# A change to a kernel

A Trainium2 kernel in Tile. Each change is traced through the code before it is run; then its result is given, and at the end why.

## The inputs

From the reference program:

~~~python
kernel_name = 'mk_gnn_resnorm_d4_gnn_r16_f676d5'
~~~

The reference program's inputs, by name, type and shape:

~~~text
x: float32 [6250, 16]
src: int32 [200000]
dst: int32 [200000]
edge_attr_16: float32 [200000, 16]
edge_weight: float32 [200000]
edge_weight1: float32 [200000, 1]
L1_gnn_W_msg: float32 [16, 256]
L1_gnn_b_msg: float32 [256]
L1_gnn_W_attn: float32 [16, 256]
L1_gnn_b_attn: float32 [256]
L2_gnn_W: float32 [16, 16]
L2_gnn_b: float32 [16]
L3_gnn_eps1: float32 []
L3_gnn_w1a: float32 [16, 16]
L3_gnn_b1a: float32 [16]
L3_gnn_w1b: float32 [16, 16]
L3_gnn_b1b: float32 [16]
L3_gnn_eps2: float32 []
L3_gnn_w2a: float32 [16, 16]
L3_gnn_b2a: float32 [16]
L3_gnn_w2b: float32 [16, 16]
L3_gnn_b2b: float32 [16]
~~~

## The kernel

This version passes the check below.

~~~python
from contextlib import ExitStack
import concourse.bass as bass
import concourse.tile as tile
from concourse import mybir
from concourse.masks import make_identity
from concourse._compat import with_exitstack
F32 = mybir.dt.float32
BF16 = mybir.dt.bfloat16
I32 = mybir.dt.int32
AF = mybir.ActivationFunctionType
OP = mybir.AluOpType
AX = mybir.AxisListType
PSUM = bass.MemoryType.PSUM
DRAM = bass.MemoryType.DRAM
N, E, D = 6250, 200000, 16
P = 125
J = E // P
NJ = N // P
JB = 200
NB = J // JB
K1 = 8
BE = P * K1
NBLK = E // BE
HC = BE // 2
GN = 5
NG = NJ // GN
BIG = 1.0e38
EPS = 1e-5
@with_exitstack
def tile_gnn_resnorm(ctx: ExitStack, tc: tile.TileContext, a: dict, out: bass.AP):
    nc = tc.nc
    consts = ctx.enter_context(tc.tile_pool(name="consts", bufs=1))
    node = ctx.enter_context(tc.tile_pool(name="node", bufs=1))
    dram = ctx.enter_context(tc.tile_pool(name="dram", bufs=1, space=DRAM))
    ident = consts.tile([128, 128], F32, name="ident")
    make_identity(nc, ident)
    eps_t = consts.tile([P, 1], F32, name="eps_t")
    nc.vector.memset(eps_t, EPS)
    src = consts.tile([P, J], I32, name="src")
    nc.sync.dma_start(src, a["src"].rearrange("(p j) -> p j", j=J))
    x_cur = node.tile([P, NJ, D], F32, name="x0")
    nc.sync.dma_start(x_cur, a["x"].rearrange("(p j) f -> p j f", j=NJ))
    def divmod_const(pool, q, r, x, d, w):
        qi = pool.tile([P, w], I32, name="dm_qi")
        t = pool.tile([P, w], F32, name="dm_t")
        qf = pool.tile([P, w], F32, name="dm_q")
        rf = pool.tile([P, w], F32, name="dm_r")
        nc.vector.tensor_scalar(qi, x, 1.0 / d, -(0.5 - 0.5 / d), op0=OP.mult, op1=OP.add)
        nc.vector.tensor_copy(qf, qi)
        nc.vector.scalar_tensor_tensor(rf, qf, -float(d), x, op0=OP.mult, op1=OP.add)
        nc.vector.tensor_scalar(t, rf, 0.0, None, op0=OP.is_lt)
        nc.vector.tensor_sub(qf, qf, t)
        nc.vector.scalar_tensor_tensor(rf, t, float(d), rf, op0=OP.mult, op1=OP.add)
        nc.vector.tensor_scalar(t, rf, float(d), None, op0=OP.is_ge)
        nc.vector.tensor_add(q, qf, t)
        nc.vector.scalar_tensor_tensor(r, t, -float(d), rf, op0=OP.mult, op1=OP.add)
    keep = consts.tile([P, J], F32, name="keep")
    pen = consts.tile([P, J], F32, name="pen")
    pre = consts.tile([P, J], F32, name="pre")
    pen_d = dram.tile([E], F32, name="pen_d")
    pre_d = dram.tile([E, 1], F32, name="pre_d")
    hi = consts.tile([P, J], BF16, name="hi")
    lo = consts.tile([P, J], BF16, name="lo")
    nostart = consts.tile([D + 1, P], F32, name="nostart")
    nostart_pen = consts.tile([D + 1, P], F32, name="nostart_pen")
    idx_end = consts.tile([P, NJ], I32, name="idx_end")
    idx_part = consts.tile([P, NJ], I32, name="idx_part")
    some = consts.tile([P, NJ], F32, name="some")
    none = consts.tile([P, NJ], F32, name="none")
    pre_end = consts.tile([P, NJ, 1], F32, name="pre_end")
    seg = ctx.enter_context(ExitStack())
    sp = seg.enter_context(tc.tile_pool(name="segs", bufs=1))
    pp = seg.enter_context(tc.tile_pool(name="segp", bufs=1, space=PSUM))
    if True:
        dst = sp.tile([P, J + 1], I32, name="dst")
        nc.vector.memset(dst[0:1, 0:1], -1)
        nc.sync.dma_start(dst[0:1, 1:J + 1], a["dst"][0:J].unsqueeze(0))
        nc.sync.dma_start(dst[1:P, :], bass.AP(a["dst"].tensor, a["dst"].offset + J - 1,
                                               [[J, P - 1], [1, J + 1]]))
        nc.vector.tensor_tensor(keep, dst[:, 1:], dst[:, :J], op=OP.is_equal)
        nc.vector.tensor_scalar(pen, keep, -1.0, BIG, op0=OP.add, op1=OP.mult)
        nc.vector.tensor_tensor_scan(pre, keep, keep, 1.0, op0=OP.mult, op1=OP.min)
        nc.sync.dma_start(pen_d.rearrange("(p j) -> p j", j=J), pen)
        nc.sync.dma_start(pre_d.rearrange("(p j) o -> p (j o)", j=J), pre)
        ns = sp.tile([P, D + 1], F32, name="ns")
        nc.vector.tensor_copy(ns, pre[:, J - 1:J].to_broadcast([P, D + 1]))
        ns_ps = pp.tile([D + 1, P], F32, name="ns_ps")
        nc.tensor.transpose(ns_ps, ns, ident[:P, :P])
        nc.vector.tensor_copy(nostart, ns_ps)
        nc.vector.tensor_scalar(nostart_pen, nostart, -1.0, BIG, op0=OP.add, op1=OP.mult)
        W = 400
        for c in range(0, J, W):
            df = sp.tile([P, W], F32, name="df")
            nc.vector.tensor_copy(df, dst[:, 1 + c:1 + c + W])
            divmod_const(sp, hi[:, c:c + W], lo[:, c:c + W], df, NJ, W)
        io = sp.tile([P, P], F32, name="io")
        nc.gpsimd.iota(io, pattern=[[1, P]], base=0, channel_multiplier=0,
                       allow_small_or_imprecise_dtypes=True)
        iob = sp.tile([P, P], BF16, name="iob")
        nc.vector.tensor_copy(iob, io)
        cnt_ps = pp.tile([P, NJ], F32, name="cnt_ps")
        C = 40
        for c in range(0, J, C):
            oh = sp.tile([P, C, P], BF16, name="oh", bufs=2)
            ol = sp.tile([P, C, NJ], BF16, name="ol", bufs=2)
            nc.vector.tensor_tensor(oh, iob.unsqueeze(1).to_broadcast([P, C, P]),
                                    hi[:, c:c + C].unsqueeze(2).to_broadcast([P, C, P]), op=OP.is_equal)
            nc.vector.tensor_tensor(ol, iob[:, :NJ].unsqueeze(1).to_broadcast([P, C, NJ]),
                                    lo[:, c:c + C].unsqueeze(2).to_broadcast([P, C, NJ]), op=OP.is_equal)
            for j in range(C):
                nc.tensor.matmul(cnt_ps, oh[:, j, :], ol[:, j, :], start=(c + j == 0), stop=(c + j == J - 1))
        cnt = sp.tile([P, NJ], F32, name="cnt")
        nc.vector.tensor_copy(cnt, cnt_ps)
        nc.vector.tensor_scalar(some, cnt, 0.0, None, op0=OP.is_gt)
        nc.vector.tensor_scalar(none, cnt, 0.0, None, op0=OP.is_equal)
        run = sp.tile([P, NJ], F32, name="run")
        nc.vector.tensor_tensor_scan(run, cnt, cnt, 0.0, op0=OP.add, op1=OP.bypass)
        upper = sp.tile([P, P], F32, name="upper")
        nc.gpsimd.iota(io, pattern=[[1, P]], base=0, channel_multiplier=-1,
                       allow_small_or_imprecise_dtypes=True)
        nc.vector.tensor_scalar(upper, io, 0.0, None, op0=OP.is_gt)
        off_ps = pp.tile([P, 1], F32, name="off_ps")
        nc.tensor.matmul(off_ps, upper, run[:, NJ - 1:NJ], start=True, stop=True)
        off = sp.tile([P, 1], F32, name="off")
        nc.vector.tensor_copy(off, off_ps)
        end = sp.tile([P, NJ], F32, name="end")
        nc.vector.tensor_scalar(end, run, off, -1.0, op0=OP.add, op1=OP.add)
        nc.vector.tensor_scalar(end, end, 0.0, None, op0=OP.max)
        nc.vector.tensor_copy(idx_end, end)
        pq = sp.tile([P, NJ], F32, name="pq")
        pr = sp.tile([P, NJ], F32, name="pr")
        divmod_const(sp, pq, pr, end, J, NJ)
        nc.vector.tensor_copy(idx_part, pq)
    def gather(dst_ap, table, idx):
        nc.gpsimd.indirect_dma_start(
            out=dst_ap, out_offset=None, in_=table,
            in_offset=bass.IndirectOffsetOnAxis(ap=idx, axis=0))
    def gather_ends(dst_tile, table, idx):
        for j in range(NJ):
            gather(dst_tile[:, j, :], table, idx[:, j:j + 1])
    def layernorm(tmp, dst_ap, y):
        s = tmp.tile([P, NJ], F32, name="ln_s")
        sq = tmp.tile([P, NJ, D], F32, name="ln_sq")
        nc.vector.tensor_reduce(s, y, AX.X, OP.add)
        nc.vector.tensor_scalar(s, s, 1.0 / D, None, op0=OP.mult)
        nc.vector.tensor_sub(y, y, s.unsqueeze(2).to_broadcast([P, NJ, D]))
        nc.vector.tensor_mul(sq, y, y)
        nc.vector.tensor_reduce(s, sq, AX.X, OP.add)
        nc.scalar.activation(s, s, AF.Sqrt, bias=eps_t, scale=1.0 / D)
        nc.vector.reciprocal(s, s)
        nc.vector.tensor_mul(dst_ap, y, s.unsqueeze(2).to_broadcast([P, NJ, D]))
    def edge_scan(tag, table, F, message, is_max):
        rows_d = dram.tile([E, F], F32, name=f"rows_{tag}")
        carry_d = dram.tile([P, F], F32, name=f"carry_{tag}")
        rows_v = rows_d.rearrange("(p j) f -> p j f", j=J)
        with tc.tile_pool(name=f"es_{tag}", bufs=3) as ep, \
                tc.tile_pool(name=f"ec_{tag}", bufs=1) as cp, \
                tc.tile_pool(name=f"eps_{tag}", bufs=1, space=PSUM) as pp:
            prev = None
            for b in range(NB):
                xb = ep.tile([P, JB, F], F32, name="xb")
                for j in range(JB):
                    gather(xb[:, j, :], table, src[:, b * JB + j:b * JB + j + 1])
                message(xb, b)
                sc = ep.tile([P, JB, F], F32, name="sc", bufs=2)
                for f in range(F):
                    if is_max:
                        init = -BIG if prev is None else prev[:, JB - 1, f:f + 1]
                        nc.vector.tensor_tensor_scan(sc[:, :, f], pen[:, b * JB:(b + 1) * JB], xb[:, :, f],
                                                     init, op0=OP.add, op1=OP.max)
                    else:
                        init = 0.0 if prev is None else prev[:, JB - 1, f:f + 1]
                        nc.vector.tensor_tensor_scan(sc[:, :, f], keep[:, b * JB:(b + 1) * JB], xb[:, :, f],
                                                     init, op0=OP.mult, op1=OP.add)
                nc.sync.dma_start(rows_v[:, b * JB:(b + 1) * JB, :], sc)
                prev = sc
            tails_ps = pp.tile([F, P], F32, name="tails_ps")
            tl = cp.tile([P, F], F32, name="tl")
            nc.vector.tensor_copy(tl, prev[:, JB - 1, :])
            nc.tensor.transpose(tails_ps, tl, ident[:P, :P])
            tails = cp.tile([F, P], F32, name="tails")
            nc.vector.tensor_copy(tails, tails_ps)
            car = cp.tile([F, P + 1], F32, name="car")
            nc.vector.memset(car[:, 0:1], -BIG if is_max else 0.0)
            if is_max:
                nc.vector.tensor_tensor_scan(car[:, 1:], nostart_pen[:F], tails, -BIG, op0=OP.add, op1=OP.max)
            else:
                nc.vector.tensor_tensor_scan(car[:, 1:], nostart[:F], tails, 0.0, op0=OP.mult, op1=OP.add)
            car_ps = pp.tile([P, F], F32, name="car_ps")
            nc.tensor.transpose(car_ps, car[:, :P], ident[:F, :F])
            carry = cp.tile([P, F], F32, name="carry")
            nc.vector.tensor_copy(carry, car_ps)
            nc.sync.dma_start(carry_d, carry)
        return rows_d, carry_d
    def at_nodes(tmp, rows_d, carry_d, F, is_max):
        y = tmp.tile([P, NJ, F], F32, name="an_y")
        c = tmp.tile([P, NJ, F], F32, name="an_c")
        gather_ends(y, rows_d, idx_end)
        gather_ends(c, carry_d, idx_part)
        if is_max:
            pe = tmp.tile([P, NJ], F32, name="an_pe")
            nc.vector.tensor_scalar(pe, pre_end.rearrange("p j o -> p (j o)"), -1.0, BIG, op0=OP.add, op1=OP.mult)
            nc.vector.tensor_add(c, c, pe.unsqueeze(2).to_broadcast([P, NJ, F]))
            nc.vector.tensor_max(y, y, c)
        else:
            nc.vector.tensor_mul(c, c, pre_end.to_broadcast([P, NJ, F]))
            nc.vector.tensor_add(y, y, c)
        nc.vector.tensor_mul(y, y, some.unsqueeze(2).to_broadcast([P, NJ, F]))
        return y
    def new_table(t_sb, F, tag):
        t = dram.tile([N, F], F32, name=f"table_{tag}")
        nc.sync.dma_start(t.rearrange("(p j) f -> p j f", j=NJ), t_sb)
        return t
    with tc.tile_pool(name="l0", bufs=1) as lp:
        ew = lp.tile([P, J], F32, name="ew")
        nc.sync.dma_start(ew, a["edge_weight"].rearrange("(p j) -> p j", j=J))
        def tanh_message(xb, b):
            nc.vector.tensor_mul(xb, xb, ew[:, b * JB:(b + 1) * JB].unsqueeze(2).to_broadcast([P, JB, D]))
            nc.scalar.activation(xb, xb, AF.Tanh)
        rows, carry = edge_scan("l0", a["x"], D, tanh_message, False)
        gather_ends(pre_end, pre_d, idx_end)
        y = at_nodes(lp, rows, carry, D, False)
        nc.vector.tensor_add(y, y, x_cur)
        x1 = node.tile([P, NJ, D], F32, name="x1")
        layernorm(lp, x1, y)
        x_cur = x1
    seg.close()
    t1 = new_table(x_cur, D, "x1")
    rows1 = dram.tile([E, D], F32, name="rows_l1")
    with tc.tile_pool(name="l1c", bufs=1) as cp, tc.tile_pool(name="l1i", bufs=3) as ip, \
            tc.tile_pool(name="l1w", bufs=3) as wp, \
            tc.tile_pool(name="l1tr", bufs=2, space=PSUM) as ptr, \
            tc.tile_pool(name="l1mm", bufs=5, space=PSUM) as pmm, \
            tc.tile_pool(name="l1o", bufs=1, space=PSUM) as po:
        src1 = cp.tile([P, NBLK, K1], I32, name="src1")
        nc.sync.dma_start(src1, a["src"].rearrange("(b p k) -> p b k", p=P, k=K1))
        w_m = cp.tile([D, 256], F32, name="w_m")
        w_a = cp.tile([D, 256], F32, name="w_a")
        b_m = cp.tile([128, 2, 1], F32, name="b_m")
        b_a = cp.tile([128, 2, 1], F32, name="b_a")
        nc.sync.dma_start(w_m, a["L1_gnn_W_msg"])
        nc.sync.dma_start(w_a, a["L1_gnn_W_attn"])
        for h in range(2):
            nc.sync.dma_start(b_m[:, h, :], a["L1_gnn_b_msg"][h * 128:(h + 1) * 128].unsqueeze(1))
            nc.sync.dma_start(b_a[:, h, :], a["L1_gnn_b_attn"][h * 128:(h + 1) * 128].unsqueeze(1))
        spread = cp.tile([D, D, D], F32, name="spread")
        nc.vector.tensor_copy(spread, ident[:D, :D].unsqueeze(2).to_broadcast([D, D, D]))
        spread = spread.rearrange("i a o -> i (a o)")
        gath = cp.tile([128, D], F32, name="gath")
        nc.vector.tensor_reduce(gath, ident.rearrange("m (a o) -> m o a", o=D), AX.X, OP.add)
        def load(b):
            e0 = b * BE
            hg = ip.tile([P, K1, D], F32, name="hg", bufs=4)
            for k in range(K1):
                gather(hg[:, k, :], t1, src1[:, b, k:k + 1])
            ef = ip.tile([P, K1, D], F32, name="ef", bufs=4)
            nc.sync.dma_start(ef, a["edge_attr_16"][e0:e0 + BE, :].rearrange("(p k) f -> p k f", k=K1))
            pn = ip.tile([128, BE], F32, name="pn", bufs=4)
            nc.sync.dma_start(pn, pen_d[e0:e0 + BE].partition_broadcast(128))
            return hg, ef, pn
        def turn(hg, ef, pn):
            hT = ip.tile([D, BE], F32, name="hT", bufs=2)
            fT = ip.tile([D, BE], F32, name="fT", bufs=2)
            for g, T in ((hg, hT), (ef, fT)):
                Tv = T.rearrange("f (p k) -> f k p", k=K1)
                for s in range(2):
                    tr = ptr.tile([D, K1 // 2, P], F32, name="tr")
                    for k in range(K1 // 2):
                        nc.tensor.transpose(tr[:, k, :], g[:, s * (K1 // 2) + k, :], ident[:P, :P])
                    nc.scalar.copy(Tv[:, s * (K1 // 2):(s + 1) * (K1 // 2), :], tr)
            return hT, fT, pn
        def widen(h, hT, fT, pn):
            hb = wp.tile([128, BE], F32, name="hb")
            for s in range(2):
                cs = slice(s * HC, (s + 1) * HC)
                hb_ps = pmm.tile([128, HC], F32, name="mm")
                nc.tensor.matmul(hb_ps, spread[:, h * 128:(h + 1) * 128], hT[:, cs], start=True, stop=True)
                nc.scalar.copy(hb[:, cs], hb_ps)
            return hb
        def front(h, hb, hT, fT, pn, before):
            hs = slice(h * 128, (h + 1) * 128)
            e2 = wp.tile([128, BE + 1], F32, name="e2")
            e1 = wp.tile([128, BE], F32, name="e1")
            for s in range(2):
                cs = slice(s * HC, (s + 1) * HC)
                wa_ps = pmm.tile([128, HC], F32, name="mm")
                nc.tensor.matmul(wa_ps, w_a[:, hs], fT[:, cs], start=True, stop=True)
                nc.vector.scalar_tensor_tensor(e2[:, 1 + s * HC:1 + (s + 1) * HC], wa_ps, b_a[:, h, :],
                                               hb[:, cs], op0=OP.add, op1=OP.mult)
                wm_ps = pmm.tile([128, HC], F32, name="mm")
                nc.tensor.matmul(wm_ps, w_m[:, hs], fT[:, cs], start=True, stop=True)
                nc.vector.scalar_tensor_tensor(e1[:, cs], wm_ps, b_m[:, h, :],
                                               hb[:, cs], op0=OP.add, op1=OP.mult)
            U = wp.tile([128, BE], F32, name="U")
            S = wp.tile([128, BE], F32, name="S")
            T = wp.tile([128, BE], F32, name="T")
            if before is None:
                nc.vector.memset(e2[:, 0:1], 0.0)
                init = 0.0
            else:
                nc.vector.tensor_copy(e2[:, 0:1], before[0][:, BE:BE + 1])
                init = before[1][:, BE - 1:BE]
            nc.vector.tensor_tensor_scan(U, e2[:, :BE], pn, init, op0=OP.max, op1=OP.add)
            nc.vector.tensor_sub(S, e2[:, 1:], U)
            nc.vector.tensor_scalar(T, S, 0.0, None, op0=OP.min)
            nc.vector.tensor_scalar(S, S, 0.0, None, op0=OP.max)
            nc.scalar.activation(T, T, AF.Exp)
            nc.scalar.activation(S, S, AF.Exp, scale=-1.0)
            nc.gpsimd.tensor_mul(e1, e1, T)
            return e2, U, S, T, e1
        def back(S, T, e1, before):
            L = wp.tile([128, BE], F32, name="L")
            A = wp.tile([128, BE], F32, name="A")
            R = wp.tile([128, BE], F32, name="R", bufs=4)
            il, ia = (0.0, 0.0) if before is None else (x[:, BE - 1:BE] for x in before)
            nc.vector.tensor_tensor_scan(L, S, T, il, op0=OP.mult, op1=OP.add)
            nc.vector.tensor_tensor_scan(A, S, e1, ia, op0=OP.mult, op1=OP.add)
            nc.scalar.activation(R, L, AF.Ln)
            nc.scalar.activation(R, R, AF.Exp, scale=-1.0)
            nc.gpsimd.tensor_mul(R, R, A)
            return L, A, R
        def finish(b, q):
            o_ps = po.tile([P, K1, D], F32, name="o_ps")
            for k in range(K1):
                for h in range(2):
                    nc.tensor.matmul(o_ps[:, k, :], q[h].rearrange("m (p k) -> m k p", k=K1)[:, k, :], gath,
                                     start=(h == 0), stop=(h == 1))
            o_sb = ip.tile([P, K1, D], F32, name="o_sb")
            nc.scalar.copy(o_sb, o_ps)
            nc.sync.dma_start(rows1[b * BE:(b + 1) * BE, :].rearrange("(p k) f -> p k f", k=K1), o_sb)
        NU = 2 * NBLK
        loaded = {b: load(b) for b in range(2)}
        turned, wide, fronts, backs = {}, {}, {}, {}
        with tc.manual_schedule():
            nc.scalar.preload_act_table_set("natural_log_exp_and_others")
            turned[0] = turn(*loaded.pop(0))
            wide[0] = widen(0, *turned[0])
            for u in range(NU + 2):
                b, h = divmod(u, 2)
                if u < NU:
                    if h == 0 and b + 2 < NBLK:
                        loaded[b + 2] = load(b + 2)
                    if h == 0 and b + 1 < NBLK:
                        turned[b + 1] = turn(*loaded.pop(b + 1))
                    if u + 1 < NU:
                        wide[u + 1] = widen(1 - h, *turned[(u + 1) // 2])
                    before = fronts.pop(u - 2)[:2] if u >= 2 else None
                    fronts[u] = front(h, wide.pop(u), *turned[b], before)
                    if h == 1:
                        turned.pop(b)
                if 1 <= u <= NU:
                    before = backs[u - 3][:2] if u >= 3 else None
                    backs[u - 1] = back(*fronts[u - 1][2:], before)
                if u >= 3 and h == 1:
                    finish(b - 1, (backs[u - 3][2], backs[u - 2][2]))
                    backs.pop(u - 3)
    with tc.tile_pool(name="l1n", bufs=1) as lp:
        y = lp.tile([P, NJ, D], F32, name="y1")
        gather_ends(y, rows1, idx_end)
        nc.vector.tensor_mul(y, y, some.unsqueeze(2).to_broadcast([P, NJ, D]))
        nc.vector.tensor_add(y, y, x_cur)
        x2 = node.tile([P, NJ, D], F32, name="x2")
        layernorm(lp, x2, y)
        x_cur = x2
    t2 = new_table(x_cur, D, "x2")
    G = GN * D
    def block_diagonal(name):
        t = consts.tile([G, G], F32, name=f"bd_{name}")
        nc.vector.memset(t, 0.0)
        for g in range(GN):
            nc.sync.dma_start(t[g * D:(g + 1) * D, g * D:(g + 1) * D], a[name])
        return t
    def row(name):
        t = consts.tile([P, D], F32, name=f"row_{name}")
        nc.sync.dma_start(t, a[name].partition_broadcast(P))
        return t
    def column(name):
        t = consts.tile([G, 1], F32, name=f"col_{name}")
        for g in range(GN):
            nc.sync.dma_start(t[g * D:(g + 1) * D, :], a[name].unsqueeze(1))
        return t
    w2 = block_diagonal("L2_gnn_Wt")
    b2 = row("L2_gnn_b")
    gin_w = []
    for i in (1, 2):
        ep1 = consts.tile([P, 1], F32, name=f"eps_{i}")
        nc.sync.dma_start(ep1, a[f"L3_gnn_eps{i}"].partition_broadcast(P))
        nc.vector.tensor_scalar(ep1, ep1, 1.0, None, op0=OP.add)
        gin_w.append((ep1, block_diagonal(f"L3_gnn_w{i}a"), column(f"L3_gnn_b{i}a"),
                      block_diagonal(f"L3_gnn_w{i}b"), row(f"L3_gnn_b{i}b")))
    def to_columns(tmp, pp, y):
        yT = tmp.tile([G, NG, P], F32, name="yT")
        for g0 in range(0, NG, 4):
            n = min(4, NG - g0)
            tr = pp.tile([G, 4, P], F32, name="ntr")
            for g in range(n):
                nc.tensor.transpose(tr[:, g, :], y[:, (g0 + g) * GN:(g0 + g + 1) * GN, :].rearrange("p j f -> p (j f)"),
                                    ident[:P, :P])
            nc.vector.tensor_copy(yT[:, g0:g0 + n, :], tr[:, :n, :])
        return yT
    def to_nodes(tmp, pp, yT, w, b):
        o = tmp.tile([P, NJ, D], F32, name="tn_o")
        for g0 in range(0, NG, 5):
            ps = pp.tile([P, 5, G], F32, name="tn_ps")
            for g in range(5):
                nc.tensor.matmul(ps[:, g, :], yT[:, g0 + g, :], w, start=True, stop=True)
            nc.vector.tensor_add(o[:, g0 * GN:(g0 + 5) * GN, :], ps.rearrange("p g (j f) -> p (g j) f", f=D),
                                 b.unsqueeze(1).to_broadcast([P, 5 * GN, D]))
        return o
    x3 = node.tile([P, NJ, D + 1], F32, name="x3")
    with tc.tile_pool(name="l2", bufs=1) as lp, tc.tile_pool(name="l2p", bufs=2, space=PSUM) as pp:
        ew1 = lp.tile([P, J], F32, name="ew1")
        nc.sync.dma_start(ew1, a["edge_weight1"].rearrange("(p j) o -> p (j o)", j=J))
        def scaled_message(xb, b):
            nc.vector.tensor_mul(xb, xb, ew1[:, b * JB:(b + 1) * JB].unsqueeze(2).to_broadcast([P, JB, D]))
        rows, carry = edge_scan("l2", t2, D, scaled_message, True)
        y = at_nodes(lp, rows, carry, D, True)
        o = to_nodes(lp, pp, to_columns(lp, pp, y), w2, b2)
        nc.vector.tensor_add(o, o, x_cur)
        layernorm(lp, x3[:, :, :D], o)
        nc.vector.tensor_copy(x3[:, :, D], none)
    t3 = new_table(x3, D + 1, "x3")
    def gin(tag, table, xt, ws, lp, pp):
        ep1, wa, ba, wb, bb = ws
        rows, carry = edge_scan(tag, table, D + 1, lambda xb, b: None, False)
        agg = at_nodes(lp, rows, carry, D + 1, False)
        bad = lp.tile([P, NJ], F32, name="gin_bad")
        nc.vector.tensor_add(bad, agg[:, :, D], xt[:, :, D])
        nc.vector.tensor_scalar(bad, bad, 0.0, None, op0=OP.is_gt)
        z = lp.tile([P, NJ, D], F32, name="gin_z")
        nc.vector.scalar_tensor_tensor(z, xt[:, :, :D], ep1, agg[:, :, :D], op0=OP.mult, op1=OP.add)
        zT = to_columns(lp, pp, z).rearrange("q g p -> q (g p)")
        uT = lp.tile([G, NG, P], F32, name="uT")
        uTf = uT.rearrange("q g p -> q (g p)")
        for c in range(0, NG * P, 500):
            n = min(500, NG * P - c)
            ps = pp.tile([G, 500], F32, name="gin_ps")
            nc.tensor.matmul(ps[:, :n], wa, zT[:, c:c + n], start=True, stop=True)
            nc.scalar.activation(uTf[:, c:c + n], ps[:, :n], AF.Relu, bias=ba)
        return to_nodes(lp, pp, uT, wb, bb), bad
    h3 = node.tile([P, NJ, D + 1], F32, name="h3")
    with tc.tile_pool(name="l3a", bufs=1) as lp, tc.tile_pool(name="l3ap", bufs=2, space=PSUM) as pp:
        o, bad = gin("l3a", t3, x3, gin_w[0], lp, pp)
        nc.vector.tensor_scalar(h3[:, :, :D], o, 0.0, None, op0=OP.max)
        nc.vector.tensor_copy(h3[:, :, D], bad)
    t4 = new_table(h3, D + 1, "h3")
    with tc.tile_pool(name="l3b", bufs=1) as lp, tc.tile_pool(name="l3bp", bufs=2, space=PSUM) as pp:
        o, bad = gin("l3b", t4, h3, gin_w[1], lp, pp)
        m = lp.tile([P, NJ], F32, name="ls_m")
        ex = lp.tile([P, NJ, D], F32, name="ls_ex")
        nc.vector.tensor_reduce(m, o, AX.X, OP.max)
        nc.vector.tensor_sub(o, o, m.unsqueeze(2).to_broadcast([P, NJ, D]))
        nc.scalar.activation(ex, o, AF.Exp)
        nc.vector.tensor_reduce(m, ex, AX.X, OP.add)
        nc.scalar.activation(m, m, AF.Ln)
        nc.vector.tensor_sub(o, o, m.unsqueeze(2).to_broadcast([P, NJ, D]))
        nc.vector.tensor_add(o, o, x3[:, :, :D])
        res = lp.tile([P, NJ, D], F32, name="res")
        layernorm(lp, res, o)
        nc.vector.tensor_scalar(bad, bad, BIG, BIG, op0=OP.mult, op1=OP.mult)
        nc.vector.tensor_sub(bad, bad, bad)
        nc.vector.tensor_add(res, res, bad.unsqueeze(2).to_broadcast([P, NJ, D]))
        nc.sync.dma_start(out.rearrange("(p j) f -> p j f", j=NJ), res)
_INS = ['x', 'src', 'dst', 'edge_attr_16', 'edge_weight', 'edge_weight1',
        'L1_gnn_W_msg', 'L1_gnn_b_msg', 'L1_gnn_W_attn', 'L1_gnn_b_attn', 'L2_gnn_W', 'L2_gnn_b',
        'L3_gnn_eps1', 'L3_gnn_w1a', 'L3_gnn_b1a', 'L3_gnn_w1b', 'L3_gnn_b1b',
        'L3_gnn_eps2', 'L3_gnn_w2a', 'L3_gnn_b2a', 'L3_gnn_w2b', 'L3_gnn_b2b']
def kernel(**inputs):
    import numpy as _np
    import concourse.bacc as _bacc
    from concourse.bass_utils import run_bass_kernel_spmd as _run
    nc = _bacc.Bacc("TRN2", target_bir_lowering=False, num_devices=1)
    arrays, args = {}, {}
    for name in _INS:
        v = _np.asarray(inputs[name])
        if name == 'L2_gnn_W':
            name, v = 'L2_gnn_Wt', v.T
        v = _np.ascontiguousarray(v).reshape(v.shape or (1,))
        arrays[f"in_{name}"] = v
        args[name] = nc.dram_tensor(f"in_{name}", v.shape, mybir.dt.from_np(v.dtype), kind="ExternalInput").ap()
    out = nc.dram_tensor("out_0", (N, D), F32, kind="ExternalOutput").ap()
    with tile.TileContext(nc) as tc:
        tile_gnn_resnorm(tc, args, out)
    r = _run(nc, [arrays], core_ids=[0])
    return r.results[0]["out_0"]
~~~

## The check

Each version is built for the chip and then run in the instruction-level simulator with its race detector on. The run must end, and the outputs must be finite and agree with the reference within bounds. A version can fail by a data race, a semaphore race, a deadlock, NaN or inf, wrong values, a read of memory that it has not written, or a refusal by the build. The simulator fills memory that was never written with NaN and refuses most reads of bytes that still belong to an earlier tile. Tile gives a tile its slot at its first write; tiles of one tag take their slots in the order in which the code first writes them, while other ready work may be reordered; a deadlock over slots is found when the kernel is built.

## Change 1, to the kernel above

~~~diff
--- before.py
+++ after.py
@@ -270,7 +270,7 @@
                     nc.scalar.copy(Tv[:, s * (K1 // 2):(s + 1) * (K1 // 2), :], tr)
             return hT, fT, pn
         def widen(h, hT, fT, pn):
-            hb = wp.tile([128, BE], F32, name="hb")
+            hb = wp.tile([128, BE], F32, name="hb", bufs=2)
             for s in range(2):
                 cs = slice(s * HC, (s + 1) * HC)
                 hb_ps = pmm.tile([128, HC], F32, name="mm")
@@ -292,8 +292,8 @@
                 nc.vector.scalar_tensor_tensor(e1[:, cs], wm_ps, b_m[:, h, :],
                                                hb[:, cs], op0=OP.add, op1=OP.mult)
             U = wp.tile([128, BE], F32, name="U")
-            S = wp.tile([128, BE], F32, name="S")
-            T = wp.tile([128, BE], F32, name="T")
+            S = wp.tile([128, BE], F32, name="S", bufs=2)
+            T = wp.tile([128, BE], F32, name="T", bufs=2)
             if before is None:
                 nc.vector.memset(e2[:, 0:1], 0.0)
                 init = 0.0
@@ -311,7 +311,7 @@
         def back(S, T, e1, before):
             L = wp.tile([128, BE], F32, name="L")
             A = wp.tile([128, BE], F32, name="A")
-            R = wp.tile([128, BE], F32, name="R", bufs=4)
+            R = wp.tile([128, BE], F32, name="R", bufs=6)
             il, ia = (0.0, 0.0) if before is None else (x[:, BE - 1:BE] for x in before)
             nc.vector.tensor_tensor_scan(L, S, T, il, op0=OP.mult, op1=OP.add)
             nc.vector.tensor_tensor_scan(A, S, e1, ia, op0=OP.mult, op1=OP.add)
@@ -332,10 +332,10 @@
         loaded = {b: load(b) for b in range(2)}
         turned, wide, fronts, backs = {}, {}, {}, {}
         with tc.manual_schedule():
-            nc.scalar.preload_act_table_set("natural_log_exp_and_others")
             turned[0] = turn(*loaded.pop(0))
             wide[0] = widen(0, *turned[0])
-            for u in range(NU + 2):
+            nc.scalar.preload_act_table_set("natural_log_exp_and_others")
+            for u in range(NU + 3):
                 b, h = divmod(u, 2)
                 if u < NU:
                     if h == 0 and b + 2 < NBLK:
@@ -351,9 +351,9 @@
                 if 1 <= u <= NU:
                     before = backs[u - 3][:2] if u >= 3 else None
                     backs[u - 1] = back(*fronts[u - 1][2:], before)
-                if u >= 3 and h == 1:
-                    finish(b - 1, (backs[u - 3][2], backs[u - 2][2]))
-                    backs.pop(u - 3)
+                if u >= 4 and h == 0:
+                    finish(b - 2, (backs.pop(u - 4)[2], backs[u - 3][2]))
+                    backs.pop(u - 5, None)
     with tc.tile_pool(name="l1n", bufs=1) as lp:
         y = lp.tile([P, NJ, D], F32, name="y1")
         gather_ends(y, rows1, idx_end)
~~~

### Trace

1. The diff, hunk by hunk.
 - `widen`: tag `hb` in pool `l1w` goes from the pool default of 3 slots to 2.
 - `front`: tags `S` and `T` go from 3 slots to 2.
 - `back`: tag `R` goes from 4 slots to 6.
 - Driver: `preload_act_table_set` moves behind `turn(0)` and `widen(0)`, and the loop bound becomes `NU + 3`.
 - Finish: it runs at even `u >= 4` with block `b - 2`, operands `backs.pop(u - 4)[2]` and `backs[u - 3][2]`, then `backs.pop(u - 5, None)`.
 - No semaphore, PSUM pool, shape or DRAM tensor is edited.

2. Constants. `BE` = 125·8 = 1000, `NBLK` = 200, `NU` = 400. The loop now covers u = 0..402. A [128, 1000] fp32 tile takes 4000 bytes per partition. Slots change by -1 (`hb`), -1 (`S`), -1 (`T`) and +2 (`R`), net -1. The pool shrinks by about 4000 bytes, so space cannot become the fault.

3. `hb` with 2 slots. The program order is `widen(0)`; at u=0 `widen` for unit 1, then `front(0)`; at u=1 `widen` for unit 2, then `front(1)`. Does unit 2's first write, `nc.scalar.copy(hb[:, cs], hb_ps)`, need a slot whose reader comes later? It takes the slot of hb(0). Its readers are the two `scalar_tensor_tensor` instructions per half in `front(0)`, all issued in trip 0. At u=200, `widen` for 201 takes the slot of hb(199), read in `front(199)` in trip 199. At u=398, hb(399) takes that of hb(397). At u=399, `if u + 1 < NU` is false. Every release precedes the new write in program order, so ScalarE waits for older VectorE work and no cycle forms. Two live tiles, hb(u) and hb(u+1), fit exactly.

4. `S` and `T` with 2 slots. `front(u)` runs before `back(u-1)` in one trip, so S(u) and S(u-1) overlap. Does `nc.vector.tensor_sub(S, e2[:, 1:], U)` at u=2 find a free slot? It reuses S(0), whose last readers are the `L` and `A` scans of `back(0)`, issued in trip 1. T(0) is read by `nc.gpsimd.tensor_mul(e1, e1, T)` in trip 0 and by the `L` scan in trip 1. At u=200, S(198) was consumed in trip 199. At u=399, S(397) was consumed in trip 398.

5. Could the carry between units keep an old S or T alive? `before = fronts.pop(u - 2)[:2]` takes only `e2` and `U`, which keep 3 slots. `front(u)` writes e2(u) over e2(u-3) while reading e2(u-2), and `U` follows the same pattern. Only two units of `S` and `T` are ever needed.

6. In-place updates inside the smaller rings. `nc.scalar.activation(S, S, AF.Exp, scale=-1.0)` runs on ScalarE after VectorE's max, and `e1` is multiplied on GpSimd while VectorE scans S and T. These are dependencies within one tile, and Tile generates the semaphores from tile access history. A smaller ring adds waits from new writer to old readers: `tensor_sub` into S(u) waits on VectorE scans of unit u-2, and T(u) additionally waits on the GpSimd multiply of unit u-2. Neither older instruction waits on anything from unit u.

7. Finish indices at the first trip. At u=4, b=2, h=0. First `backs[3] = back(..., backs[1][:2])`, then `finish(0, (R0, R1))`. R0 and R1 came from trips 1 and 2. `backs.pop(-1, None)` returns `None` harmlessly; keys 1, 2 and 3 remain.

8. Next trips. At u=5, `before = backs[2][:2]` exists. At u=6, `backs[5]` uses `backs[3]`; finish(1) pops 2, reads 3, and pops 1. At u=7, `backs[4]` is read. At u=8, `backs[5]` is read; finish(2) pops 4, reads 5, and pops 3. No key is requested after its pop: key u-4 was last a predecessor in trip u-1, and key u-5 in trip u-2. Thus the dictionary raises no KeyError.

9. Middle and end. At u=200, b=100, finish(98) uses R196 and R197, the two halves of block 98. At u=400, `if u < NU` is false but `1 <= u <= NU` holds: `back(399)` takes `backs[397]`, then finish(198) uses R396 and R397. At u=401 neither condition applies. At u=402, b=201: finish(199) pops 398 and reads 399. Blocks 0..199 are each finished once, so `rows1` is fully written before `gather_ends(y, rows1, idx_end)`. The bound `NU + 3` is exactly what the last block needs.

10. `R` ring. Just before finish(b-2) at trip u, R(u-4) through R(u-1) are live, four tiles. R(u), made in trip u+1, follows that finish; R(u+1), made in trip u+2, comes before the next finish, when R(u-2)..R(u+1) are live. With six slots, R6 at u=7 takes R0's slot, whose matmuls were issued in trip 4. `L` and `A` stay at 3 slots: `back(3)` writes over L0, whose last scan reader was `back(2)` and whose Ln reader was `back(0)`. A0's GpSimd reader was also in `back(0)`.

11. PSUM at the later finish. `o_ps` has one slot of 8·16·4 = 512 bytes, padded to one bank; the pools hold 2+5+1 = 8 banks. Each `o_ps[:, k, :]` group closes (`h` = 0, then 1) before the next k opens, so a later start clearing bits does not disturb a finished sum. The next finish waits on `nc.scalar.copy(o_sb, o_ps)`, issued two trips before.

12. The moved preload. Which ScalarE functions now run before it? Only `nc.scalar.copy` in `turn(0)` and `widen(0)`. The Trainium skill's page "ScalarE: Activation LUTs" states that copy appears in every set as a filler, so whichever set remained from Sqrt computes it. The first Exp is in `front(0)`, after the preload, and Ln follows in `back(0)`; `natural_log_exp_and_others` has both. The operands of the moved call are unchanged.

13. Loads feeding the reordered work. `load(b + 2)` takes the fourth-slot ring of `hg`, `ef` and `pn`. At u=2b the old tiles pn(b-2) were last read in `front(2b-3)`. The delayed finish reads none of them. `o_sb` has 3 slots and is read only by its own store.

14. Weighing. All reduced rings keep exactly the number of tiles alive in program order, the finish indices pair the proper halves, and the tail trip covers block 199. The riskiest new access is the write of S(u) and T(u) into the slots of unit u-2; it is closed by `backs[u - 1] = back(*fronts[u - 1][2:], before)` in the previous trip. A remaining small doubt is how the builder treats the preload behind copies, which the printed lines do not show. The forecast is a pass.

Verdict before the run: it passes the check (chance of passing: 95 in 100).

### Result

The version passed the check.

## Why change 1 passed

A near version was refused by the build:

~~~text
ValueError: Not enough space for pool "l1w" with 117.28125 kb per partition, max_allocated=0 in MemoryType.SB. There was 109.90625 kb per partition left
  Pool allocated at kernel.py:231
  line 483, in kernel: tile_gnn_resnorm(tc, args, out)
~~~

From that version to this one:

~~~diff
--- before.py
+++ after.py
@@ -271,5 +271,5 @@
             return hT, fT, pn
         def widen(h, hT, fT, pn):
-            hb = wp.tile([128, BE], F32, name="hb")
+            hb = wp.tile([128, BE], F32, name="hb", bufs=2)
             for s in range(2):
                 cs = slice(s * HC, (s + 1) * HC)
@@ -293,6 +293,6 @@
                                                hb[:, cs], op0=OP.add, op1=OP.mult)
             U = wp.tile([128, BE], F32, name="U")
-            S = wp.tile([128, BE], F32, name="S")
-            T = wp.tile([128, BE], F32, name="T")
+            S = wp.tile([128, BE], F32, name="S", bufs=2)
+            T = wp.tile([128, BE], F32, name="T", bufs=2)
             if before is None:
                 nc.vector.memset(e2[:, 0:1], 0.0)
~~~

The change raises `R` to `bufs=6`, so SBUF space is the place to break. The rule comes from the message: pool `l1w` may take 109.90625 kb per partition, which is 112544 bytes. A [128, 1000] fp32 tile takes 4000 bytes; `e2` takes 4004, padded to 4032.

With `hb`, `S` and `T` at the default of three slots there are 27·4000 + 3·4032 = 120096 bytes, exactly the 117.28125 kb refused. `bufs=2` on all three removes 12000, leaving 108096 bytes (105.5625 kb), which fits. Any two of the cuts would leave 112096 and still fit by this sum (not run). The earlier passing kernel, with `R` at 4, also sums to 112096, only 448 bytes under the limit.

The cuts are safe for ordering. `widen` for unit u+1 follows `front(u-1)`, the last reader of the `hb` slot it takes. `front(u)` writes `S` and `T` after `backs[u - 1] = back(*fronts[u - 1][2:], before)` of the previous trip has issued the scans of unit u-2. The delayed finish needs at most four live `R` tiles of six, and `NU + 3` reaches u=402, where block 199 is finished.

The trace in hindsight. The forecast was right. Step 2 decided space by the net change of one slot, about 4000 bytes less, against a kernel that already fits; it did not form the total, whose margin before was only 448 bytes. Steps 3, 4 and 7 to 10 decided slots, finish indices and the tail, and their recounts hold. Step 14 left a doubt about the moved preload: the build and simulator accepted it behind the copies, while behaviour on a chip is not run.

To carry over. When a change deepens one tag's ring and shortens others in the same pool, add the padded slots against the space left, then check that each shortened ring's old readers are issued before the write that reuses the slot.
